# A change to a kernel

A Trainium2 kernel in Tile. Each change is traced through the code before it is run; then its result is given, and at the end why.

## The inputs

From the reference program:

~~~python
kernel_name = 'mk_seq_postln_d4_jaxref_r8_31d799'
~~~

The reference program's inputs, by name, type and shape:

~~~text
L0_attn_x: float32 [8, 256, 256]
L0_attn_wq: float32 [256, 256]
L0_attn_wk: float32 [256, 64]
L0_attn_wv: float32 [256, 64]
L0_attn_wo: float32 [256, 256]
L0_ffn_gate_w: float32 [32, 256]
L0_ffn_gate_bias: float32 [32]
L0_ffn_fc1_w: float32 [128, 256]
L0_ffn_fc2_w: float32 [256, 128]
L0_ffn_w1: float32 [32, 128, 128]
L0_ffn_w2: float32 [32, 128, 128]
L0_ffn_shared_up_w: float32 [512, 256]
L0_ffn_shared_down_w: float32 [256, 512]
L1_attn_Wq: float32 [2048, 256]
L1_attn_Wk: float32 [2048, 256]
L1_attn_Wv: float32 [2048, 256]
L1_attn_Wo: float32 [256, 2048]
L1_attn_gq: float32 [128]
L1_attn_gk: float32 [128]
L1_ffn_w_router: float32 [256, 128]
L1_ffn_w_gate: float32 [256, 1024]
L1_ffn_w_up: float32 [256, 1024]
L1_ffn_w_down: float32 [128, 256]
L1_ffn_amplitudes: float32 [128, 8, 2]
L1_ffn_expert_scale: float32 [128]
L1_ffn_shared_w_gate: float32 [256, 256]
L1_ffn_shared_w_up: float32 [256, 256]
L1_ffn_shared_w_down: float32 [256, 256]
L2_attn_Wu: float32 [256, 256]
L2_attn_bu: float32 [256]
L2_attn_Wv: float32 [256, 256]
L2_attn_bv: float32 [256]
L2_attn_Wg1: float32 [64, 256]
L2_attn_bg1: float32 [64]
L2_attn_Wg2: float32 [256, 64]
L2_attn_bg2: float32 [256]
L2_attn_conv_w: float32 [256, 1, 3]
L2_attn_conv_b: float32 [256]
L2_ffn_w_gate: float32 [256, 1024]
L2_ffn_w_up: float32 [256, 1024]
L2_ffn_w_down: float32 [1024, 256]
L3_attn_Wq: float32 [256, 512]
L3_attn_Wk: float32 [256, 128]
L3_attn_Wv: float32 [256, 64]
L3_attn_Wo: float32 [256, 256]
L3_attn_lq1: float32 [16, 16]
L3_attn_lq2: float32 [16, 16]
L3_attn_lk1: float32 [16, 16]
L3_attn_lk2: float32 [16, 16]
L3_attn_rms_w: float32 [16]
L3_ffn_gate: float32 [256, 32]
L3_ffn_gate_up_proj: float32 [32, 256, 192]
L3_ffn_down_proj: float32 [32, 96, 256]
~~~

## The kernel

This version passes the check below. Parts that the changes do not touch are left out, as marked.

~~~python
import math
from contextlib import ExitStack
from functools import partial
import concourse.bass as bass
import concourse.bass_types as bass_types
import concourse.tile as tile
from concourse import mybir
from concourse._compat import with_exitstack
F32 = mybir.dt.float32
BF16 = mybir.dt.bfloat16
I32 = mybir.dt.int32
U32 = mybir.dt.uint32
# ... lines 13 to 15 left out
P = 128
NB = 8
T = 256
D = 256
BLK = 512
NBLK = NB * T // BLK
LN_EPS = 1e-5
NEG = -1e30
LOG_EXP = "natural_log_exp_and_others"
GROUPS = ((0, 4), (4, 4))
GROUPS0 = ((0, 4), (4, 4))
# ... lines 27 to 33 stand in the diff
class Model:
    def __init__(self, ctx, tc, ins, out):
        self.tc, self.nc, self.ins, self.out = tc, tc.nc, ins, out
        nc = self.nc
        self.const = ctx.enter_context(tc.tile_pool(name="const", bufs=1, side="left"))
        self.small = ctx.enter_context(tc.tile_pool(name="small", bufs=4, side="left"))
# ... lines 40 to 45 left out
        self.rows, self.outs = (
            [
                nc.dram_tensor(f"{x}{g}", (n * P, D), F32, kind="Internal").ap()
                for g, n in enumerate(TILES)
# ... lines 50 to 52 left out
        self.lrows, self.louts = (
            [
                nc.dram_tensor(f"{x}{g}", (n * P, d), F32, kind="Internal").ap()
                for g, n in enumerate(TILES0)
# ... lines 57 to 59 left out
        self.left = []
        self.scattering = False
# ... lines 62 to 64 left out
        self.X = [c.tile([P, 2, D], F32, name=f"X{b}", tag=f"X{b}") for b in range(NB)]
# ... lines 66 to 82 left out
    def load_rest(self):
# ... lines 84 to 86 left out
        self.load_x(2, NB)
# ... lines 88 to 96 left out
    def behind(self, *call):
        left, self.left = self.left, [call] if call else []
        for f, *args in left:
            f(*args)
    def after(self, *call):
        self.left.append(call)
# ... lines 103 to 108 left out
    def load(self, pool, name, shape, split=1, eng=None):
        eng = eng or self.nc.sync
        t = pool.tile(list(shape), F32, name=f"w_{name}", tag=f"w_{name}", bufs=1)
        src = self.ins[name]
        if split == 1:
            eng.dma_start(out=t, in_=src)
        else:
            step = shape[1] // split
            for i in range(split):
                s = slice(i * step, (i + 1) * step)
                eng.dma_start(out=t[:, s], in_=src[:, s])
        return t
# ... lines 121 to 147 left out
    def norm(self, b, r):
        self.normed(b, r, *self.moments(r))
        self.norm_done(b)
    def rsqrt_bits(self, out, v, eng):
# ... lines 152 to 158 left out
        for _ in range(3):
# ... lines 160 to 163 left out
    def moments(self, r, by_bits=False):
        nc = self.nc
        st = self.small.tile([P, 2, 6], F32, tag="bnst", name="bnst")
        mv = self.small.tile([P, 2, 2], F32, tag="bnmv", name="bnmv")
        rstd = self.small.tile([P, 2], F32, tag="rstd", name="rstd")
        for t in range(2):
            nc.vector.bn_stats(st[:, t, :], r[:, t, :])
            nc.vector.bn_aggr(mv[:, t, :], st[:, t, :])
        if by_bits:
            v = self.small.tile([P, 4], F32, tag="rs", name="rsv")[:, :2]
            nc.vector.tensor_scalar(v, mv[:, :, 1], LN_EPS, None, ALU.add)
            self.rsqrt_bits(rstd, v, nc.vector)
        else:
            self.rsqrt(rstd, mv[:, :, 1], 1.0, LN_EPS)
        return mv, rstd
# ... lines 179 to 184 left out
    def norm_done(self, b, last=None):
        if self.last if last is None else last:
# ... lines 187 to 194 left out
    def softmax_rows(self, out, logits, n, rows):
# ... lines 196 to 200 left out
        for t in range(rows):
            nc.scalar.activation(
                out[:, t, :n], logits[:, t, :], AF.Exp,
                bias=nm[:, t : t + 1], scale=1.0, accum_out=sm[:, t : t + 1],
# ... lines 205 to 219 left out
    def attn0_load(self, pool):
        return dict(
# ... lines 222 to 224 left out
            wq=self.load(pool, "a0_wq", [P, 2, 512], split=2),
# ... lines 226 to 230 left out
    def attn0(self, w, act, start=False, beside=None, between=()):
# ... lines 232 to 235 left out
        for i in range(2):
            HL = act.tile([P, 2, 4, 32], BF16, tag=f"HL{i}", name=f"HL{i}", bufs=1)
            nc.gpsimd.memset(HL, 0.0)
            HLs.append(HL)
            V = act.tile([P, 4, 4, 32], F32, tag=f"V{i}", name=f"V{i}", bufs=1)
            nc.gpsimd.memset(V, 1.0)
            Vs.append(V)
        qTs, kTs, E, pT = {}, {}, {}, {}
        def project(blk):
# ... lines 245 to 263 left out
            for i, t in enumerate((w["ck"], w["sk"])):
# ... lines 265 to 267 left out
                half.append(x)
# ... lines 269 to 288 left out
        def maxima(b, between=None):
            qT, kT, o = qTs[b // 2], kTs[b // 2], (b % 2) * T
            nm = self.small.tile([P, 2, 4, 4], F32, tag="nm0", name="nm0")
            for qc, h0, n in ((0, 0, 4), (1, 0, 2), (1, 2, 2)):
                nk = (qc + 1) * P
                ps = banks()
                for j in range(n):
                    for s in range(4):
                        r = slice(32 * s, 32 * s + 32)
                        nc.tensor.matmul(
                            ps[s][:, j * nk : (j + 1) * nk],
                            qT[r, h0 + j, o + qc * P : o + qc * P + P],
# ... lines 301 to 305 left out
                for s in range(4):
# ... lines 307 to 311 left out
                    nc.vector.tensor_reduce(
                        nm[:, qc, s, h0 : h0 + n], sc, AX.X, ALU.max, negate=True
# ... lines 314 to 332 left out
        def weights(b):
            qT, kT, o = qTs[b // 2], kTs[b // 2], (b % 2) * T
            for i, (kc, qc) in enumerate(((0, 0), (0, 1), (1, 1))):
# ... lines 336 to 360 left out
        def finish(b):
            V, t0 = Vs[(b // 2) % 2], 2 * (b % 2)
            oS = act.tile([P, 2, 4, P], F32, tag="oS", name="oS")
            for qc in range(2):
                o = self.ps("o")
                for kc in range(qc + 1):
                    for s in range(4):
                        nc.tensor.matmul(
                            o[32 * s : 32 * s + 32, :], V[:, t0 + kc, s, :],
# ... lines 370 to 374 left out
            att = act.tile([P, 2, D], F32, tag="att", name="att")
            for qc in range(2):
# ... lines 377 to 383 left out
                nc.vector.tensor_tensor(
                    att[:, qc, :].rearrange("p (s h d) -> p h s d", s=4, h=4),
# ... lines 386 to 391 left out
            for t in range(2):
                for c in range(2):
                    nc.tensor.transpose(
                        pt[:, c, t * P : (t + 1) * P], att[:, t, c * P : (c + 1) * P], self.ident
# ... lines 396 to 407 left out
            self.normed(b, r, *self.moments(r))
            yield
        zero = act.tile([P, 2, D], F32, tag="att", name="zero").rearrange("p t d -> p (t d)")
        zero = zero[:, : 3 * ROW0].rearrange("p (n d) -> p n d", n=3)
        nc.gpsimd.memset(zero, 0.0)
        for rows, tiles in zip(self.lrows, TILES0):
# ... lines 414 to 419 left out
        ends, ahead, sorting = [], [], []
        def step(queue):
            while queue:
                if next(queue[0], queue) is not queue:
                    return
                queue.pop(0)
        def fill(k, n):
            if k in (0, 2):
                for x in ends[-1:]:
                    next(x)
            if k == 0 and len(ends) > 1:
                next(ends.pop(0))
            for _ in range(n):
                step(ahead)
            if k in (3, 5):
                for x in ends[-1:]:
                    next(x)
            step(sorting)
            step(sorting)
        for _ in project(0):
            pass
        prev = maxima(0)
        for _ in range(3):
            next(prev)
        next(prev, None)
        spread(0)
        for b in range(NB):
            nxt = None
            if (b == 0 or b % 2 == 1) and (b + 3) // 2 < NBLK:
                ahead.append(project((b + 3) // 2))
            if b + 1 < NB:
# ... lines 451 to 453 left out
            if b == 0:
                steps = (3, 1, 1, 1, 1, 2)
            elif b % 2 == 1 and b < NB - 3:
                steps = (0, 2, 0, 1, 1, 1)
            elif b < NB - 3:
                steps = (0, 1, 0, 1, 1, 1)
            else:
                steps = (0, 1, 1, 1, 1, 1)
            if b == NB - 3:
                ahead.extend(between)
            mine = weights(b)
            for i in range(3):
                if nxt is not None:
                    next(nxt)
                if b > 1 and i == 1:
                    self.norm_done(b - 2)
                    if beside and b == NB - 3:
                        sorting.append(beside)
                fill(2 * i, steps[2 * i])
                next(mine)
                if i == 2 and nxt is not None:
                    next(nxt, None)
                fill(2 * i + 1, steps[2 * i + 1])
            ends.append(finish(b))
        for k in (0, 2, 3, 5):
            fill(k, 1)
            if k == 2:
                self.norm_done(NB - 2)
        next(ends.pop(0))
        while ahead:
            step(ahead)
            step(sorting)
    def attn3_load(self, pool, keep):
        wo = self.load(keep, "a3_wo", [P, 2, D])
        rms = self.load(keep, "a3_rms_w", [P, 1])
        l = pool.tile([P, 4, 256], F32, name="w_l", tag="w_l")
        for i, x in enumerate(("lq1", "lk1", "lq2", "lk2")):
            self.nc.sync.dma_start(out=l[:, i, :], in_=self.ins[f"a3_{x}"].to_broadcast([P, 256]))
        return dict(
            l=l,
            wkv=self.load(pool, "a3_wkv", [P, 2, 192]),
            wq=self.load(pool, "a3_wq", [P, 2, 512], split=2),
            wo=wo,
            rope=self.load(pool, "c_rope3", [P, 2, 4, 32]),
# ... lines 498 to 509 stand in the diff
        bank_o, bank_x = self.ps("o"), self.ps("o")
        def project(b):
            if start:
                self.transpose_x(b)
# ... lines 514 to 517 left out
            def rotated(name, x, i, bufs):
                halves = []
                for j, part in enumerate("cs"):
                    y = act.tile(list(x.shape), F32, tag=name + part, name=name, bufs=bufs)
                    tab = w["rope"][:, i, 2 * (name == "k") + j, :]
                    tab = tab.unsqueeze(len(tab.shape) - 1).to_broadcast(list(x.shape))
                    nc.vector.tensor_tensor(y, x, tab, ALU.mult)
                    halves.append(y)
# ... lines 526 to 549 left out
            for t in range(2):
# ... lines 551 to 556 left out
                qs.append(rotated("q", ps.rearrange("p (s d) -> p s d", d=32), t, 2))
# ... lines 558 to 564 left out
            for a in range(2):
                nc.scalar.activation(kT[:, a, :], ps, AF.Copy, scale=w["half"][:, a : a + 1])
# ... lines 567 to 576 left out
        class Unit:
            def __init__(u, b, qc, h0):
                u.b, u.qc, u.h0 = b, qc, h0
                u.nh = 2 - qc
                u.nk = (qc + 1) * P
            def scores(u, i):
                qT, kT = qTs[u.b], kTs[u.b]
                nk, nj = u.nk, 2 * u.nh
                if i == 0:
                    u.nm = self.small.tile([P, 4, nj], F32, tag="nm3", name="nm3")
                    u.sums = self.small.tile([P, 4, u.nh, 2], F32, tag="sums", name="sums")
                    e = act.tile([P, 4, 512], F32, tag="e", name="e", bufs=4)
                    u.e = e.rearrange("p s (h a k) -> p s h a k", h=u.nh, a=2)
                two = slice(2 * i, 2 * i + 2)
                ps = self.psum_as.tile([P, 2, 512], F32, tag="pair", name="ps_pair")
                sc = ps.rearrange("p s (j k) -> p s j k", j=nj)
                e = u.e[:, two].rearrange("p s h a k -> p s (h a) k")
                sums = u.sums[:, two].rearrange("p s h a -> p s (h a)")
                for h in range(u.nh):
                    for s in range(2):
                        r = slice(64 * i + 32 * s, 64 * i + 32 * s + 32)
                        nc.tensor.matmul(
                            sc[:, s, 2 * h : 2 * h + 2, :],
                            qT[r, u.h0 + h, u.qc * P : u.qc * P + P],
                            kT[r, :, :nk],
                            start=(h == 0), stop=False,
                        )
                for s in range(2):
                    nc.tensor.matmul(
                        sc[:, s, :, nk - P :], self.identb, self.maskA[:, :nj, :],
                        start=False, stop=True,
                    )
                yield
                nm = u.nm[:, two]
                nc.vector.tensor_reduce(nm, sc, AX.X, ALU.max, negate=True)
                for s in range(2):
                    for j in range(nj):
                        nc.scalar.activation(
                            e[:, s, j, :], sc[:, s, j, :], AF.Exp,
                            bias=nm[:, s, j : j + 1], scale=1.0,
                            accum_out=sums[:, s, j : j + 1],
                        )
                yield
            def factors(u):
                g = nc.gpsimd
                u.r = self.small.tile([P, 4, u.nh, 2], F32, tag="r3", name="r3")
                nc.vector.reciprocal(u.r, u.sums)
                c = self.small.tile([P, 4, u.nh], F32, tag="c3", name="c3")
                g.tensor_tensor(c, u.sums[:, :, :, 0], u.r[:, :, :, 1], ALU.mult)
                g.tensor_tensor(c, c, nlam[:, :, u.h0 : u.h0 + u.nh], ALU.mult)
                for i in range(2):
                    diag = u.e[:, 2 * i : 2 * i + 2, :, 0, u.nk - P :]
                    g.affine_select(
                        diag, diag, pattern=[[0, 2], [0, u.nh], [-1, P]],
                        compare_op=ALU.is_ge, fill=NEG, base=0, channel_multiplier=1,
                    )
# ... lines 633 to 638 stand in the diff
                    u.mx = self.small.tile([P, 4, u.nh], F32, tag="nmd", name="nmd")
                    u.less = [
                        act.tile([P, 2, u.nh], F32, tag="less", name="less", bufs=4)
                        for _ in range(2)
                    ]
                for s in (2 * i, 2 * i + 1):
                    for h in range(u.nh):
                        d = u.e[:, s, h, 0, :]
                        nc.vector.tensor_tensor_reduce(
                            out=d, in0=d, in1=u.e[:, s, h, 1, :],
# ... lines 649 to 655 stand in the diff
                if i == 0:
                    u.p = []
                ps = self.ps("t").rearrange("p (s c q) -> p s c q", s=2, c=2)
                less = u.less[i].unsqueeze(3).to_broadcast([P, 2, u.nh, P])
                for first in (True, False):
                    for s in range(2):
                        for c in range(2):
                            if not first:
                                x = less[:, s, c % u.nh, :]
                            elif u.qc == 0:
                                x = u.e[:, 2 * i + s, c, 0, :]
                            else:
                                x = u.e[:, 2 * i + s, 0, 0, c * P : (c + 1) * P]
                            nc.tensor.matmul(
                                ps[:, s, c, :], x, self.ident, is_transpose=True,
                                start=(first and s == 0 and c == 0),
                                stop=(not first and s == 1 and c == 1),
                            )
                p = act.tile([P, 2, 2, P], F32, tag="p", name="p", bufs=4)
                nc.scalar.activation(
                    p.rearrange("p s c q -> p (s c q)"),
                    ps.rearrange("p s c q -> p (s c q)"), AF.Exp,
                )
                u.p += [p[:, 0], p[:, 1]]
            def values(u):
                V = Vs[u.b % 3]
                o = bank_o.rearrange("p (h q) -> p h q", h=4)
                for c in range(1 + u.qc):
                    for s in range(4):
                        out = o[32 * s : 32 * s + 32, u.h0 : u.h0 + u.nh, :]
                        x = u.p[s] if u.qc == 0 else u.p[s][:, c : c + 1, :]
                        nc.tensor.matmul(
                            out, V[:, c, s, :], x, start=(c == 0), stop=(c == u.qc)
                        )
                if u.h0 + u.nh == 4:
# ... lines 691 to 696 stand in the diff
                squares[b] = []
            att = atts[b]
            pt = bank_x.rearrange("p (h s d) -> p h s d", h=4, s=4)
            for h in range(4):
                nc.tensor.transpose(
                    pt[:, h].rearrange("p s d -> p (s d)"), oSs[b, qc][:, h, :], self.ident
                )
            ri = self.small.tile([P, 4, 4], F32, tag="ri0", name="ri0")
            nc.vector.reciprocal(ri, pt[:, :, :, 16])
            nc.vector.tensor_tensor(
                att[:, qc, :].rearrange("p (s h d) -> p h s d", s=4, h=4),
                pt[:, :, :, 0:16],
                ri.unsqueeze(3).to_broadcast([P, 4, 4, 16]),
# ... lines 710 to 716 stand in the diff
                gather(b, 1)
                yield
            att, sqs = atts[b], squares[b]
            ms = self.small.tile([P, 2, 16], F32, tag="ms", name="ms")
            for qc in range(2):
# ... lines 722 to 732 stand in the diff
            g.tensor_tensor(ms, ms, rr, ALU.mult)
            g.tensor_scalar(ms, ms, -0.5, 1.5, ALU.mult, ALU.add)
            g.tensor_tensor(rr, rr, ms, ALU.mult)
            for qc in range(2):
                av = att[:, qc, :].rearrange("p (h d) -> p h d", d=16)
# ... lines 738 to 742 left out
            for t in range(2):
                for c in range(2):
                    nc.tensor.transpose(
                        pt[:, c, t * P : (t + 1) * P], att[:, t, c * P : (c + 1) * P], self.ident
                    )
            aT = keep.tile([P, 2, T], F32, tag="aT", name="aT", bufs=1)
# ... lines 749 to 751 left out
            for t in range(2):
                for c in range(2):
                    nc.tensor.matmul(
                        y[:, t, :], aT[:, c, t * P : (t + 1) * P], wo[:, c, :],
# ... lines 756 to 768 stand in the diff
        def step(queue, n=1):
            while n and queue:
                if next(queue[0], StopIteration) is StopIteration:
                    queue.pop(0)
                else:
                    n -= 1
        for _ in project(0):
            pass
        e = []
        l = w["l"]
        for i in range(2):
            pr = l[:, 2 * i, :]
            nc.vector.tensor_tensor(pr, pr, l[:, 2 * i + 1, :], ALU.mult)
            sm = act.tile([P, 16], F32, tag=f"lsm{i}", name="lsm", bufs=1)
            nc.vector.tensor_reduce(sm, pr.rearrange("p (h d) -> p h d", d=16), AX.X, ALU.add)
# ... lines 784 to 790 stand in the diff
        wo = w["wo"]
        nc.vector.tensor_scalar(wo, wo, w["rms"], 1.0 - lam_init, ALU.mult, ALU.mult)
# ... lines 793 to 809 stand in the diff
                if i == 1 and at(1):
                    at(1).factors()
                if at(2):
                    at(2).differences(i)
                if i == 0:
                    if n % 6 != 1:
                        step(projections)
                    step(self.late)
                    step(others)
                    continue
                if at(4):
                    at(4).values()
                step(ends)
                b, back = divmod(n - 8, len(units) // NB)
                if b >= 0 and back == 0:
                    gather(b, 0)
# ... lines 826 to 835 stand in the diff
        nc.gpsimd.tensor_copy(behind, w["behind"])
        ones = act.tile([P, P], BF16, tag="r_ones", name="r_ones", bufs=1)
        nc.gpsimd.memset(ones, 1.0)
        fi = act.tile([P, n, K], F32, tag="r_fi", name="r_fi", bufs=1)
# ... lines 840 to 852 left out
        count, rank = (
            self.ps(tag)[:, : n * E].rearrange("p (t e) -> p t e", e=E) for _ in range(2)
# ... lines 855 to 864 left out
        slot = upto
        nc.vector.tensor_tensor(slot, rank, upto, ALU.add)
        yield
        tiles = act.tile([P, E], F32, tag="r_tiles", name="r_tiles", bufs=1)
        ends = act.tile([P, E], F32, tag="r_ends", name="r_ends", bufs=1)
        nc.vector.tensor_scalar(ti, ti, 7, None, ALU.arith_shift_right)
        nc.vector.tensor_copy(tiles, ti)
        nc.vector.tensor_tensor_scan(ends, self.one32[:, :E], tiles, 0.0, ALU.mult, ALU.add)
        base = act.tile([P, E], F32, tag="r_base", name="r_base", bufs=1)
        nc.vector.tensor_tensor(base, ends, tiles, ALU.subtract)
# ... lines 875 to 886 left out
        slots = keep.tile([P, n, K], U32, tag=f"{name}_slots", name="r_slots", bufs=1)
        nc.vector.tensor_copy(slots, fs.rearrange("p k t -> p t k"))
        yield
        return one, slots, ends
    def tile_experts(self, w, act, keep, name, ends, tag="t"):
        nc, E = self.nc, ends.shape[1]
        past = act.tile([P, E], F32, tag="r_past", name="r_past", bufs=1)
        nc.vector.tensor_scalar(past, ends, w["iota"][:, 32:33], None, ALU.is_le)
# ... lines 895 to 901 left out
        expert = keep.tile([1, P], I32, tag=f"{name}_te", name="r_te", bufs=1)
# ... lines 903 to 916 left out
    def ffn0_load(self, pool, keep):
        return dict(
            gate_fc1=self.load(pool, "f0_gate_fc1", [P, 2, 32 + P]),
            bias=self.load_row(pool, "f0_bias", 32),
            w1=self.load(pool, "f0_w1", [P, 32, P], split=4),
            behind=self.load(pool, "c_behind", [P, P]),
            iota=self.load(pool, "c_iota", [P, 33]),
            up=self.load(pool, "f0_up", [P, 2, 512]),
            down=self.load(pool, "f0_down", [P, 4, D]),
            fc2=self.load(keep, "f0_fc2", [P, D]),
        )
    def ffn0_sort(self, w, g, act, keep, tag="a"):
# ... lines 929 to 934 left out
        lat = keep.tile([P, n, 2, ROW0], F32, tag="lat", name="lat", bufs=1)
# ... lines 936 to 972 left out
        one, slots, ends = yield from self.place(
            w, act, keep, f"f0{g}", idx[:, :, 0:2], n, E=4, tag=tag
# ... lines 975 to 984 left out
        expert = yield from self.tile_experts(w, act, keep, f"f0{g}", ends, tag=tag)
# ... lines 986 to 1012 left out
    def ffn0_shared(self, w, blk, act, tags=("hs", "relu"), bufs=2, banks="as"):
# ... lines 1014 to 1016 left out
        for m in range(4):
            pu = self.ps(banks[m % len(banks)])
            for c in range(2):
                nc.tensor.matmul(
                    pu, w["up"][:, c, m * P : (m + 1) * P], xT[:, c, :],
# ... lines 1022 to 1027 left out
        for i in range(2):
            y = self.ps("o").rearrange("p (t d) -> p t d", t=2)
            for t in range(2):
                cols = slice((2 * i + t) * P, (2 * i + t + 1) * P)
                for m in range(4):
                    nc.tensor.matmul(
                        y[:, t, :], hs[:, m, cols], w["down"][:, m, :],
# ... lines 1035 to 1041 left out
    def ffn0_experts(self, w1, w2, g, act):
        nc = self.nc
        rows, outs, expert = self.lrows[g], self.louts[g], self.sorted0[g][1]
        tiles = TILES0[g]
# ... lines 1046 to 1055 left out
        def turn(j):
# ... lines 1057 to 1068 left out
        def up(s):
# ... lines 1070 to 1080 left out
        def down(s):
# ... lines 1082 to 1105 left out
        turn(0)
        yield
        for s in range(2 * tiles + 2):
            if s < 2 * tiles:
                up(s)
            if s % 2 == 0 and s // 2 + 1 < tiles:
                turn(s // 2 + 1)
            if s >= 2:
                down(s - 2)
            yield
    def ffn0_combine(self, w, g, keep):
        nc = self.nc
        first, n = GROUPS0[g]
        slots, _ = self.sorted0[g]
        ys = {}
        for t in range(2 * n + 1):
            if t < 2 * n:
                ys[t] = keep.tile([P, 2, P], F32, tag="yk", name="yk", bufs=3)
# ... lines 1124 to 1130 left out
            if i < 0:
                continue
            acc = keep.tile([P, P], F32, tag="acc", name="acc", bufs=2)
# ... lines 1134 to 1138 left out
            yT = keep.tile([P, P], F32, tag=f"yT{i % 2}", name="yT", bufs=1)
# ... lines 1140 to 1142 left out
            if i % 2 == 1:
# ... lines 1144 to 1148 left out
                m = self.moments(r)
# ... lines 1150 to 1156 left out
    def ffn0(self, w, act, keep, temp, sort, then, start=False):
        w2 = self.load(act, "f0_w2", [P, 32, P], split=4)
        w1, w2 = (x.rearrange("p (g e) f -> p g (e f)", g=4) for x in (w["w1"], w2))
        if start:
            for b in range(NB):
                self.transpose_x(b)
            for blk in range(2):
                for _ in self.ffn0_shared(w, blk, act):
                    pass
            sort = self.ffn0_sort(w, 0, temp, keep)
        tiles = self.ffn0_experts(w1, w2, 0, act)
        for i, _ in enumerate(self.ffn0_shared(w, 2, act)):
            next(sort, None)
            next(sort, None)
            if i == 3 and not start:
                self.norm_done(NB - 1)
            if i == 4:
                for _ in sort:
                    pass
                sort = self.ffn0_sort(w, 1, temp, keep)
                next(tiles)
                then()
            if i == 6:
                next(tiles)
        for _ in tiles:
            next(sort, None)
        for _ in sort:
            pass
        put = self.ffn0_combine(w, 0, keep)
        tiles = self.ffn0_experts(w1, w2, 1, act)
        for i, _ in enumerate(self.ffn0_shared(w, 3, act)):
            next(put, None)
            if i in (3, 5):
                next(tiles)
        for _ in tiles:
            next(put, None)
        for _ in put:
            pass
        return self.ffn0_combine(w, 1, keep)
    def attn1_load(self, pool):
        w = {x: self.load(pool, f"a1_{x}", [P, 2, 2048], split=2) for x in ("wq", "wk", "wv")}
# ... lines 1198 to 1200 left out
    def attn1(self, w, act, beside, then, start=False):
        nc = self.nc
        eps = 1e-5
        w["wo"] = self.load(act, "a1_wo", [P, 16, D], split=2)
        gqk = self.small.tile([P, 1], F32, tag="gqk", name="gqk", bufs=1)
        nc.vector.tensor_tensor(gqk, w["gq"], w["gk"], ALU.mult)
        attTs, ends = {}, []
        class Unit:
# ... lines 1209 to 1224 left out
            def squares(u, ps, out):
                sq = act.tile([P, 4, P], F32, tag="sq", name="sq")
                nc.scalar.activation(sq.rearrange("p h d -> p (h d)"), ps, AF.Square)
                nc.vector.tensor_reduce(out, sq, AX.X, ALU.add)
# ... lines 1229 to 1249 left out
            def values(u, t):
                ps = u.project("wv", t)
                if t == 0:
                    u.V = act.tile([P, 2, 512], F32, tag="V", name="V")
                (nc.vector.tensor_copy if t == 0 else nc.scalar.copy)(u.V[:, t, :], ps)
            def turned(u, x, t):
                pt = self.ps("t").rearrange("p (h t) -> p h t", h=4)
                for j in range(4):
                    nc.tensor.transpose(pt[:, j, :], x[t][:, j, :], self.ident)
                tok = slice(t * P, (t + 1) * P)
                if x is u.q:
                    if t == 0:
                        u.qT = act.tile([P, 4, T], F32, tag="qT", name="qT")
                    nc.vector.tensor_copy(u.qT[:, :, tok], pt)
                else:
                    nc.scalar.mul(u.kT[:, :, tok], pt, gqk)
            def scores(u, qc, h0):
                n = 2 - qc
                n *= 2
                nk = (qc + 1) * P
                if h0 == 0:
                    if qc == 0:
                        u.p, u.sums = {}, {}
                    u.p[qc] = act.tile([P, 4, nk], F32, tag=f"p{qc}", name="p")
                    u.sums[qc] = self.small.tile([P, 4], F32, tag="sums", name="sums")
                sc = self.ps("s").rearrange("p (j k) -> p j k", k=nk)
                for j in range(n):
                    nc.tensor.matmul(
                        sc[:, j, :], u.qT[:, h0 + j, qc * P : (qc + 1) * P],
                        u.kT[:, h0 + j, 0:nk], start=True, stop=True,
                    )
                mx = self.small.tile([P, 4], F32, tag="nm", name="nm")
                for j in range(n):
                    nc.vector.tensor_tensor_reduce(
                        out=u.p[qc][:, h0 + j, :], in0=sc[:, j, :], in1=self.tri[:, 2 * P - nk :],
                        scale=1.0, scalar=2 * NEG, op0=ALU.add, op1=ALU.max,
                        accum_out=mx[:, j : j + 1],
                    )
                nm = self.small.tile([P, 4], F32, tag="nms", name="nms")
                r = u.rq[:, 4 * qc + h0 : 4 * qc + h0 + n]
                nc.vector.scalar_tensor_tensor(
                    nm[:, :n], mx[:, :n], -1.0, r, ALU.mult, ALU.mult
                )
                for j in range(n):
                    nc.scalar.activation(
                        u.p[qc][:, h0 + j, :], u.p[qc][:, h0 + j, :], AF.Exp,
                        bias=nm[:, j : j + 1], scale=r[:, j : j + 1],
                        accum_out=u.sums[qc][:, h0 + j : h0 + j + 1],
                    )
# ... lines 1299 to 1332 left out
        def finish(b):
            y = self.ps("o").rearrange("p (t d) -> p t d", t=2)
            for t in range(2):
                for h in range(16):
                    nc.tensor.matmul(
                        y[:, t, :], attTs[b][:, h, t * P : (t + 1) * P], w["wo"][:, h, :],
                        start=(h == 0), stop=(h == 15),
                    )
            yield
            r = self.residual(b, y)
            m = self.moments(r)
            yield
            self.normed(b, r, *m)
            yield
            self.norm_done(b)
            yield
        def step():
            while ends and next(ends[0], StopIteration) is StopIteration:
                ends.pop(0)
            for _ in range(1):
                if others and next(others[0], StopIteration) is StopIteration:
                    others.pop(0)
                    then()
        others = [beside]
# ... lines 1357 to 1359 left out
        units = [Unit(b, g) for b in range(NB) for g in range(4)]
        for n in range(len(units) + 2):
            def at(back, f, *args):
                if 0 <= n - back < len(units):
                    u = units[n - back]
                    getattr(u, f)(*(getattr(u, a) if a in ("k", "q") else a for a in args))
# ... lines 1366 to 1400 left out
    def ffn1_load(self, pool):
        return dict(
            router=self.load(pool, "f1_router", [P, 2, P]),
            amp=self.load(pool, "f1_amp", [P, 8, 2]),
            scale=self.load_row(pool, "f1_scale", P),
            gate=self.load(pool, "f1_gate", [P, 2, 1024], split=2),
            up=self.load(pool, "f1_up", [P, 2, 1024], split=2),
            down=self.load(pool, "f1_down", [P, D]),
# ... lines 1409 to 1452 left out
    def ffn1(self, w, act, start=False):
        nc = self.nc
        sq = act.tile([P, 8, 2], F32, tag="m_sq", name="m_sq", bufs=1)
# ... lines 1456 to 1463 left out
        if start:
            for b in range(NB):
# ... lines 1466 to 1481 left out
        def routed(blk, W):
            xT = self.xT[blk]
            pm = self.ps("t")
            for t in range(4):
                tok = slice(t * P, (t + 1) * P)
                bs = act.tile([P, 2, 512], F32, tag="bs", name="bs", bufs=3)
                for half in range(2):
                    cols = slice(half * 512, half * 512 + 512)
                    pg, pu = self.ps("a"), self.ps("s")
                    for x, name in ((pg, "gate"), (pu, "up")):
# ... lines 1492 to 1510 left out
                ms.append((blk, t, pm, m))
                if len(ms) > 2:
                    turn()
        def turn():
            blk, t, pm, m = ms.pop(0)
# ... lines 1516 to 1520 left out
            for i in range(2):
                y = self.ps("o").rearrange("p (t d) -> p t d", t=2)
                for t in range(2):
                    tt = 2 * i + t
                    nc.tensor.matmul(y[:, t, :], mT[:, tt, :], w["down"], start=True, stop=False)
# ... lines 1526 to 1541 left out
        while ms:
            turn()
# ... lines 1544 to 1557 left out
    def attn2(self, w, act, start=False):
# ... lines 1559 to 1561 left out
        for rows, tiles in zip(self.rows, TILES):
# ... lines 1563 to 1569 left out
        for i in range(2):
            hT = act.tile([65, BLK], F32, tag=f"hT{i}", name="hT", bufs=1)
            nc.vector.memset(hT[64:65, :], 1.0)
            hTs.append(hT)
        bu = w["bu"].unsqueeze(1).to_broadcast([P, 2, D])
        for blk in range(NBLK):
# ... lines 1576 to 1585 left out
            nc.scalar.activation(hT[:64, :], ph[:64, :], AF.Relu, bias=w["bg1"], scale=1.0)
# ... lines 1587 to 1604 left out
            for r in range(2):
# ... lines 1606 to 1613 left out
                nc.scalar.activation(gT, pg, AF.Sigmoid, bias=w["bg2"][:, r : r + 1], scale=1.0)
# ... lines 1615 to 1657 left out
    def ffn2_load(self, pool):
        return dict(
            gate=self.load(pool, "f2_gate", [P, 2, 1024], split=2),
            up=self.load(pool, "f2_up", [P, 2, 1024], split=2),
            down=self.load(pool, "f2_down", [P, 8, D], split=2),
        )
    def ffn2(self, w, act, start=False):
        nc = self.nc
        H, A, ys = {}, {}, {}
        def products(n, j):
# ... lines 1668 to 1675 left out
            for x, name in ((pg, "gate"), (pu, "up")):
# ... lines 1677 to 1684 left out
        def choose(n):
# ... lines 1686 to 1688 left out
            at = {p: i for i, p in enumerate([(0, 1), (0, 2), (1, 3), (2, 3), (0, 3), (1, 2)])}
            b = {p: c[:, i, :] for p, i in at.items()}
# ... lines 1691 to 1704 left out
            for j, (x, op, least) in enumerate((
# ... lines 1706 to 1711 left out
        def outputs(n, i):
# ... lines 1713 to 1716 left out
            for t in range(2):
                tok = slice((2 * i + t) * P, (2 * i + t + 1) * P)
                for m in range(4 * half, 4 * half + 4):
                    nc.tensor.matmul(
                        y[:, t, :], H[blk][:, m, tok], w["down"][:, m, :],
                        start=(m == 0 and t == 0), stop=(m == 7 and t == 1),
                    )
        def finish(blk):
            bs = (2 * blk, 2 * blk + 1)
            rs = [self.residual(b, ys[blk, i]) for i, b in enumerate(bs)]
            yield
            ms = []
            for b, r in zip(bs, rs):
                ms.append(self.moments(r))
                if b == bs[1]:
                    self.normed(bs[0], rs[0], *ms[0])
                yield
            self.normed(bs[1], rs[1], *ms[1])
            yield
            for b in bs:
                self.norm_done(b)
                yield
        if start:
            for b in range(NB):
                self.transpose_x(b)
        ends, n_all = [], 2 * NBLK
        chosen = iter(())
        for n in range(n_all + 1):
            for j in range(4):
                if n < n_all:
                    products(n, j)
                next(chosen, None)
                while ends and next(ends[0], StopIteration) is StopIteration:
                    ends.pop(0)
            if n < n_all:
                chosen = choose(n)
                for _ in range(2):
                    next(chosen)
            if n:
                for i in range(2):
                    outputs(n - 1, i)
                if n % 2 == 0:
                    ends.append(finish(n // 2 - 1))
        next(ends[-1])
        if self.last:
            for x in ends:
                for _ in x:
                    pass
        else:
            self.late = ends
    def ffn3_load(self, pool):
        return dict(
# ... lines 1769 to 1771 left out
            gup=self.load(pool, "f3_gup", [P, 32, 2, 192], split=8),
        )
    def ffn3_sort(self, w, g, act, each=1):
        nc = self.nc
        first, n = GROUPS[g]
# ... lines 1777 to 1799 left out
        one, slots, ends = yield from self.place(w, act, self.const, f"f3{g}", idx[:, :, 0:4], n)
# ... lines 1801 to 1803 left out
        next(rows)
        expert = yield from self.tile_experts(w, act, self.const, f"f3{g}", ends)
# ... lines 1806 to 1813 left out
        self.scattering = True
        yield
        for i, _ in enumerate(rows):
            if i % each == each - 1:
                yield
        self.scattering = False
    def ffn3_experts(self, w, g, act):
        nc = self.nc
        rows, outs, expert, tiles = self.rows[g], self.outs[g], self.sorted[g][2], TILES[g]
# ... lines 1823 to 1833 left out
        def turn(j):
# ... lines 1835 to 1841 left out
        def up(j):
# ... lines 1843 to 1857 left out
        def turn_back(j):
            pt = self.ps("s")[:96, :P]
            nc.tensor.transpose(pt, h[j], self.ident)
            hT[j] = act.tile([96, P], F32, tag="hT", name="hT", bufs=LAG)
            nc.scalar.copy(hT[j], pt)
        def down(j):
            ps = self.ps("o")[:, :D]
            nc.tensor.matmul(
                ps, hT[j], self.down[:, bass.ds(er[j], 1), :].rearrange("p o d -> p (o d)"),
# ... lines 1867 to 1873 left out
            if i == 2 or j == tiles - 1:
                nc.sync.dma_start(
                    out=outs[(j - i) * P : (j + 1) * P].rearrange("(n p) d -> p n d", p=P),
                    in_=y[:, : i + 1],
# ... lines 1878 to 1890 stand in the diff
            yield
    def ffn3_combine(self, g, act, ahead):
        nc = self.nc
        first, n = GROUPS[g]
        wt, slots, _ = self.sorted[g]
        ys, rs = {}, {}
        for t in range(2 * n + ahead):
# ... lines 1898 to 1915 left out
                yield
            if i >= 0 and i % 2 == 1:
                m = self.moments(rs[b], g == 1 and i < 2 * n - 1)
                yield
# ... lines 1920 to 1945 stand in the diff
                next(put, None)
        for _ in put:
            pass
        for _ in self.ffn3_combine(1, act, 1):
            pass
@with_exitstack
def tile_layers(ctx: ExitStack, tc: tile.TileContext, ins, out, phases):
    m = Model(ctx, tc, ins, out)
    sides = ("left", "right")
    stack = {}
    keeps, kept = {}, {}
    def open_weights(i):
        s = ExitStack()
        load = getattr(m, phases[i] + "_load")
        args = []
        if phases[i] in ("ffn0", "attn3"):
            keeps[i] = ExitStack()
            kept[i] = keeps[i].enter_context(
                tc.tile_pool(name=f"keep{i}", bufs=1, side=sides[i % 2])
            )
            args = [kept[i]]
# ... lines 1967 to 1971 left out
        stack[i] = (s, load(pool, *args))
    open_weights(0)
    m.load_rest()
    left = []
    for i, name in enumerate(phases):
        m.last = i == len(phases) - 1
        with tc.tile_pool(name=f"act{i}", bufs=2, side=sides[i % 2]) as act:
            if not m.last and name not in ("ffn0", "attn1"):
                open_weights(i + 1)
            w, start = stack[i][1], i == 0
            engines = COMPUTE | {mybir.EngineType.SP} if name == "ffn0" else COMPUTE
            with tc.manual_schedule(engines=engines) if name in MANUAL else ExitStack():
                if name == "attn0":
                    beside, between = None, []
                    if not m.last:
                        wn = stack[i + 1][1]
                        left = beside = m.ffn0_sort(wn, 0, m.temp, kept[i + 1], "t")
# ... lines 1989 to 1992 left out
                    m.attn0(w, act, start, beside, between)
                elif name == "ffn0":
                    then = partial(open_weights, i + 1) if not m.last else list
                    left = m.ffn0(w, act, kept[i], m.temp, left, then, start=start)
                elif name == "attn1":
                    def then(i=i):
                        keeps[i - 1].close()
                        open_weights(i + 1)
                    m.attn1(w, act, left, then, start=start)
# ... lines 2002 to 2015 stand in the diff
        stack[i][0].close()
def lay_out(i):
    import numpy as np
    def tiles(a):
# ... lines 2020 to 2022 left out
    L0, L1, L2, L3 = (
        {k[3:]: np.asarray(v) for k, v in i.items() if k.startswith(f"L{n}_")} for n in range(4)
    )
    o = {"x": L0["attn_x"]}
    turn = (np.arange(16) + 8) % 16
    q = L0["attn_wq"].reshape(D, 4, 4, 16).transpose(0, 2, 1, 3)
    k = L0["attn_wk"].reshape(D, 4, 16)
    o["a0_wq"] = tiles(np.concatenate([q, q[..., turn]], axis=3).reshape(D, -1))
    o["a0_wk"] = tiles(
        np.stack([k, k, k[..., turn], k[..., turn]], 2)
# ... lines 2033 to 2066 left out
    for x in ("gate", "up"):
# ... lines 2068 to 2078 left out
    o["f3_down"] = L3["ffn_down_proj"].transpose(1, 0, 2)
# ... lines 2080 to 2099 left out
    o["c_rope3"] = (
        np.stack([c * f(0.25), s * f(0.25), c, s], 1).reshape(2, P, 4, 32).transpose(1, 0, 2, 3)
# ... lines 2102 to 2104 left out
def kernel(**inputs):
# ... lines 2106 to 2115 left out
    out = nc.dram_tensor("out_x", (NB, T, D), F32, kind="ExternalOutput").ap()
# ... lines 2117 to 2120 left out
~~~

## The check

Each version is built for the chip and then run in the instruction-level simulator with its race detector on. The run must end, and the outputs must be finite and agree with the reference within bounds. A version can fail by a data race, a semaphore race, a deadlock, NaN or inf, wrong values, a read of memory that it has not written, or a refusal by the build. The simulator fills memory that was never written with NaN and refuses most reads of bytes that still belong to an earlier tile. Tile gives a tile its slot at its first write; tiles of one tag take their slots in the order in which the code first writes them, while other ready work may be reordered; a deadlock over slots is found when the kernel is built.

## Change 1, to the kernel above

~~~diff
--- before.py
+++ after.py
@@ -27,7 +27,7 @@
 TILES = [(n * T * 4 + 32 * (P - 1)) // P for _, n in GROUPS]
 TILES0 = [(n * T * 2 + 4 * (P - 1)) // P for _, n in GROUPS0]
 ROW0 = P + 8
-LAG = 8
+LAG = 4
 COMPUTE = {getattr(mybir.EngineType, x) for x in ("PE", "DVE", "Activation", "Pool")}
 MANUAL = ("attn0", "ffn0", "attn1", "ffn2", "attn3", "ffn3")
 PHASES = ("attn0", "ffn0", "attn1", "ffn1", "attn2", "ffn2", "attn3", "ffn3")
@@ -498,12 +498,12 @@
             half=self.load(pool, "c_half3", [P, 2]),
             rms=rms,
         )
-    def attn3(self, w, act, keep, start=False, beside=None):
+    def attn3(self, w, act, keep, start=False, sort=None):
         nc = self.nc
         lam_init = 0.8 - 0.6 * math.exp(-0.3 * 0)
         Vs = []
         for i in range(3):
-            V = act.tile([P, 2, 4, 32], F32, tag=f"V{i}", name=f"V{i}", bufs=1)
+            V = keep.tile([P, 2, 4, 32], F32, tag=f"V{i}", name=f"V{i}", bufs=1)
             nc.gpsimd.memset(V, 1.0)
             Vs.append(V)
         qTs, kTs, oSs, atts, squares = {}, {}, {}, {}, {}
@@ -633,6 +633,9 @@
                     for s in (2 * i, 2 * i + 1):
                         for h in range(u.nh):
                             x = u.e[:, s, h, 1, :]
+                            if u is units[-1] and s % 2:
+                                nc.scalar.activation(x, x, AF.Copy, scale=c[:, s, h : h + 1])
+                                continue
                             g.tensor_scalar(x, x, c[:, s, h : h + 1], 1.0, ALU.mult, ALU.mult)
             def differences(u, i):
                 if i == 0:
@@ -649,7 +652,7 @@
                             scale=u.r[:, s, h, 0:1], scalar=2 * NEG,
                             op0=ALU.add, op1=ALU.max, accum_out=u.mx[:, s, h : h + 1],
                         )
-                nc.gpsimd.tensor_scalar(
+                (nc.vector if u.b == NB - 1 else nc.gpsimd).tensor_scalar(
                     u.less[i], u.mx[:, 2 * i : 2 * i + 2], -1.0, 1.0, ALU.mult, ALU.mult
                 )
             def turned(u, i):
@@ -691,6 +694,8 @@
                     oS = keep.tile([P, 4, P], F32, tag=f"oS{u.qc}", name="oS", bufs=1)
                     nc.scalar.copy(oS, o)
                     oSs[u.b, u.qc] = oS
+        def beside(b):
+            return nc.vector if b >= NB - 3 else nc.gpsimd
         def gather(b, qc):
             if qc == 0:
                 atts[b] = keep.tile([P, 2, D], F32, tag="att", name="att", bufs=1)
@@ -710,7 +715,7 @@
                 ALU.mult,
             )
             sq = keep.tile([P, D], F32, tag="asq", name="asq", bufs=2)
-            nc.gpsimd.tensor_tensor(sq, att[:, qc, :], att[:, qc, :], ALU.mult)
+            beside(b).tensor_tensor(sq, att[:, qc, :], att[:, qc, :], ALU.mult)
             squares[b].append(sq)
         def finish(b):
             if b == NB - 1:
@@ -722,11 +727,9 @@
                 nc.vector.tensor_reduce(
                     ms[:, qc, :], sqs[qc].rearrange("p (h d) -> p h d", d=16), AX.X, ALU.add
                 )
-            g = nc.gpsimd
+            g = beside(b)
             g.tensor_scalar(ms, ms, 1.0 / 16.0, 1e-8, ALU.mult, ALU.add)
             rr = self.small.tile([P, 2, 16], F32, tag="rr", name="rr")
-            if b == NB - 1:
-                nc.scalar.preload_act_table_set(LOG_EXP)
             nc.scalar.activation(rr, ms, AF.Ln)
             nc.scalar.activation(rr, rr, AF.Exp, scale=-0.5)
             g.tensor_tensor(ms, ms, rr, ALU.mult)
@@ -756,13 +759,13 @@
                         start=(c == 0), stop=(c == 1),
                     )
             r = self.residual(b, y)
-            m = self.moments(r)
+            m = self.moments(r, b == NB - 1)
             yield
             self.normed(b, r, *m)
             yield
             self.norm_done(b, last=False)
-            if beside and b == GROUPS[0][1] - 1:
-                others.append(beside(keep))
+            if sort and b == GROUPS[0][1] - 1:
+                others.append(sort(keep))
             yield
         others = []
         projections, ends = [], []
@@ -784,7 +787,7 @@
             nc.scalar.activation(sm, sm, AF.Exp)
             e.append(sm)
         nc.scalar.preload_act_table_set(LOG_EXP)
-        nlam = act.tile([P, 4, 4], F32, tag="nlam", name="nlam", bufs=1)
+        nlam = keep.tile([P, 4, 4], F32, tag="nlam", name="nlam", bufs=1)
         nl = nlam.rearrange("p s h -> p (s h)")
         nc.vector.tensor_tensor(nl, e[1], e[0], ALU.subtract)
         nc.vector.tensor_scalar(nl, nl, -lam_init, None, ALU.add)
@@ -793,17 +796,16 @@
         units = [
             Unit(b, qc, h0) for b in range(NB) for qc in range(2) for h0 in range(0, 4, 2 - qc)
         ]
-        for n in range(len(units) + 4):
+        for n, u in enumerate(units):
             def at(back):
-                return units[n - back] if 0 <= n - back < len(units) else None
-            u = at(0)
-            if u and u.qc == 0 and u.h0 == 0:
+                return units[n - back] if n >= back else None
+            if u.qc == 0 and u.h0 == 0:
                 step(projections, 100)
                 if u.b + 1 < NB:
                     projections.append(project(u.b + 1))
             for i in range(2):
-                soft = u.scores(i) if u else iter(())
-                next(soft, None)
+                soft = u.scores(i)
+                next(soft)
                 if at(3):
                     at(3).turned(i)
                 next(soft, None)
@@ -826,10 +828,24 @@
                 if b >= 0 and back == 2:
                     gather(b, 1)
                     ends.append(finish(b))
-                step(others, 1 if self.scattering else 2)
+                step(others, 1 if self.scattering and u.b < NB - 1 else 2)
+        units[-1].factors()
+        for k in range(3):
+            if k < 2:
+                for i in range(2):
+                    units[k - 2].differences(i)
+            for i in range(2):
+                units[k - 3].turned(i)
+            units[k - 4].values()
+            step(ends)
+            step(others)
+        gather(NB - 1, 0)
+        ends.append(finish(NB - 1))
+        units[-1].values()
+        while ends:
+            step(ends)
+            step(others)
         step(others, 100)
-        ends.append(finish(NB - 1))
-        return ends + others
     def place(self, w, act, keep, name, idx, n, E=32, tag="t"):
         nc, K = self.nc, idx.shape[2]
         behind = act.tile([P, P], BF16, tag="r_behind", name="r_behind", bufs=1)
@@ -1878,13 +1894,8 @@
                 )
         for j in (0, 3, 6):
             fetch(j)
-        if self.down is None:
-            self.down = self.load(act, "f3_down", [96, 32, D], split=8)
-            lag = LAG
-        else:
-            lag = 4
-        steps = ((0, turn), (1, up), (2, turn_back), (lag, down))
-        for j in range(tiles + lag):
+        steps = ((0, turn), (1, up), (2, turn_back), (LAG, down))
+        for j in range(tiles + LAG):
             for i, f in steps:
                 if 0 <= j - i < tiles:
                     f(j - i)
@@ -1920,26 +1931,21 @@
                 self.normed(b, rs[b], *m)
                 self.norm_done(b)
                 yield
-    def ffn3(self, w, act, left, start=False):
-        self.down = None
+    def ffn3(self, w, act, start=False):
+        self.down = self.load(act, "f3_down", [96, 32, D], split=8)
         if start:
             for b in range(NB):
                 self.transpose_x(b)
-            left = [self.ffn3_sort(w, 0, act)]
         if 0 not in self.sorted:
-            for x in left:
-                for _ in x:
-                    pass
-            left = []
-        left = list(left) + [self.ffn3_sort(w, 1, act)]
-        for j, _ in enumerate(self.ffn3_experts(w, 0, act)):
-            if len(left) > 1 and j % 3 != 2:
-                continue
-            while left and next(left[0], StopIteration) is StopIteration:
-                left.pop(0)
-        for x in left:
-            for _ in x:
+            for _ in self.ffn3_sort(w, 0, act):
                 pass
+        sort = self.ffn3_sort(w, 1, act)
+        next(sort)
+        for _ in self.ffn3_experts(w, 0, act):
+            for _ in range(1 if self.scattering else 2):
+                next(sort, None)
+        for _ in sort:
+            pass
         put = self.ffn3_combine(0, act, 2)
         for j, _ in enumerate(self.ffn3_experts(w, 1, act)):
             if j >= 8:
@@ -2002,14 +2008,12 @@
                 elif name == "attn3":
                     m.pairs.close()
                     m.open_pairs()
-                    beside = None
-                    if not m.last:
-                        beside = partial(m.ffn3_sort, stack[i + 1][1], 0)
-                    left = m.attn3(w, act, kept[i], start=start, beside=beside)
+                    sort = None if m.last else partial(m.ffn3_sort, stack[i + 1][1], 0)
+                    m.attn3(w, act, kept[i], start=start, sort=sort)
                     m.pairs.close()
                     m.open_pairs()
                 elif name == "ffn3":
-                    m.ffn3(w, act, left, start=start)
+                    m.ffn3(w, act, start=start)
                     keeps[i - 1].close()
                 else:
                     getattr(m, name)(w, act, start=start)
~~~

### Trace

1. Hunks in order.
- `LAG = 4`: alters `bufs=LAG` of tag `hT` and the lag of `down`.
- `attn3` signature: `beside` becomes `sort`; `V0..V2` move from `act` to `keep`.
- `factors`: the last unit's odd `s` is scaled by ScalarE.
- `differences`: `less` goes to VectorE for b = 7.
- new local `beside(b)`; `sq` and the `g` of `finish` go to VectorE for b >= 5; one table preload removed.
- `moments(r, b == NB - 1)`.
- `nlam` moves to `keep`.
- the unit loop is cut to 48 trips, with a written-out tail; nothing is returned.
- `ffn3_experts`: one lag, no load. `ffn3`: loads `f3_down` first, and the sort is stepped differently. The caller follows.

2. `LAG`. Are four `hT` slots enough? Trip m runs `turn(m)`, `up(m-1)`, `turn_back(m-2)`, `down(m-4)`. At m = 6, `hT[4]` needs the slot of `hT[0]`, which `down(0)` read at m = 4. Live at once: m-4, m-3, m-2, which is three. At the end, trip tiles+3 runs `down(tiles-1)`, and `range(tiles + LAG)` includes it. The old group 1 already ran with lag 4, so expert indices and row buffers in the left-out lines are held no longer than before. Any left-out use of `LAG` as a buffer count cannot be checked here.

3. `V` and `nlam` in `keep`. Who writes them? The same `memset(V, 1.0)` and `tensor_tensor(nl, ...)` write them first, in the same places. Do the tags collide with others in `keep`? Printed tags there are `w_a3_wo`, `w_a3_rms_w`, `oS0`, `oS1`, `att`, `asq`, `aT`, and the sort's `r_*`; none is `V0` or `nlam`. Lifetime becomes longer, never shorter: `keeps[i - 1].close()` follows `m.ffn3`. Size: 3 x 1024 + 64 = 3136 bytes leave `act6` and enter `keep6`, so attn3's own total does not move. ffn2 and ffn3 carry the 3136 bytes more, while ffn3 loses 4 x 512 = 2048 bytes of `hT`. The totals of those phases cannot be formed from the printed lines, and the growth is small.

4. `factors` on ScalarE. `nc.scalar.activation(x, x, AF.Copy, scale=c[:, s, h : h + 1])`: is it legal? `x` is SBUF, fp32, in place; the scale is a `[P, 1]` pointer operand, as `w["half"][:, a : a + 1]` is with the same function. `c` is written by two `g.tensor_tensor` calls earlier in the same function, and Tile orders ScalarE after GpSimd there. Is the value the same? The old op computes x * c * 1.0, the new one x * c + 0. The `continue` skips only the GpSimd form. `units` is bound before any call. The Trainium skill's ScalarE page lists copy among the functions present in every table set, so no wrong table is read.

5. `differences` and `beside(b)`. `less` is made from `u.mx` with -1.0 and 1.0; both are SBUF tiles starting at partition 0. `sq` multiplies `att[:, qc, :]` by itself, so both inputs share a quadrant, and the Trainium skill's VectorE hang, which needs two SBUF inputs in different quadrants, does not arise. The `ms` arithmetic is `tensor_scalar` and `tensor_tensor` in fp32, plain on VectorE. Lines 738 to 742 are left out, but the visible `av` suggests no more than elementwise work. Does the name `beside` clash? The function is local, and the old test on it has become `if sort and b == GROUPS[0][1] - 1`. Cross-engine order between `Ln`/`Exp` and the vector ops is Tile's.

6. The preload removed before `Ln`. Does correctness need it? Per the Trainium skill, a compiler pass puts a load before every activation that needs one; the preload is a matter of time only.

7. `moments(r, True)` for b = 7. `v` is written by `tensor_scalar(v, mv[:, :, 1], LN_EPS, ...)` before `rsqrt_bits(rstd, v, nc.vector)` reads it; `rstd` is its output. `ffn3_combine` already calls this path for g = 1, with three refining rounds. The body is partly left out; its constants are not seen.

8. The loop. Six units per batch, 48 in all. n = 0: `scores(0)`, and every `at(k)` for k >= 1 is None and guarded, `at(3)` included. n = 20: turned 17, factors 19, differences 18, values 16. n = 47: scores 47, turned 44, factors 46, differences 45, values 43. So the tail owes factors 47, differences 46 and 47, turned 45 to 47, values 44 to 47.

9. The tail. `units[-1].factors()` is 47. k = 0: differences 46, turned 45, values 44. k = 1: differences 47, turned 46, values 45. k = 2: `units[-1]` turned 47, `units[-2]` values 46. Then `units[-1].values()`. All owed calls occur once. Is any negative index a wrong wrap? `k - 2` is used only for k < 2, and `k - 3`, `k - 4` stay at or below -1.

10. Slots in the tail. Tag `less`, 4: differences 46 runs before turned 45, so 45 and 46 hold four; differences 47 needs 45's, freed by turned 45 at k = 0. Tag `p`, 4: turned 45 needs 43's, read by values 43 at n = 47; turned 46 needs 44's, read by values 44 at k = 0; turned 47 needs 45's, read at k = 1. Tag `e` gets no new tile. No cycle.

11. Is `bank_x` or the single `att` slot taken too soon by `gather(7, 0)`? `finish(6)` is appended at n = 46. It is stepped at n = 47 and k = 0, 1, 2: four steps. Formerly these were n = 47, 48, 49, 50, and then `gather(7, 0)` at n = 50; the count is the same. `oSs[7, 0]` comes from values 43 at n = 47, before it. `oSs[7, 1]` comes from `units[-1].values()`, before `while ends` lets `finish(7)` call `gather(b, 1)`. Closed by the order of these two lines.

12. The group 0 sort. It enters `others` in `finish(3)`, about n = 32, and gets two or three steps a trip, then the tail's, then `step(others, 100)`. Could more than 100 steps remain, leaving rows unscattered? Eight token tiles with K = 4 give about 32 scatters beside a few yields; the exact count is left out, but 100 is ample.

13. `ffn3`. `self.down` is loaded into `act` under tag `w_f3_down` before any `down`; `[96, 32, D]` takes 32 KiB, as before, in the same pool. All of `finish(0..7)` has ended, so `next(sort)` for group 1 reads finished batches. The sort gets two steps per experts trip, one while scattering; the old code stepped it singly between the same kinds of trips, so its gaps are a subset. `for _ in sort` finishes it before `ffn3_combine(0)` and experts 1. `bank_o` and `bank_x` have their last accesses inside attn3, so `ps("o")` in `down` gets a slot although the lag fell from 8 to 4.

14. Weighing. No fault was found. The riskiest access is `gather(NB - 1, 0)` into the one `att` slot while `finish(6)` is unfinished; the four steps ahead of it close it. What remains is space for 3136 bytes in unseen totals and hidden lines of `rsqrt_bits`. The forecast is a pass.

Verdict before the run: it passes the check (chance of passing: 85 in 100).

### Result

The version passed the check. It also gave the right result on a Trainium2 chip.

## Why change 1 passed

A near version deadlocked:

~~~text
DeadlockException: Deadlock detected!
Tile att_18809 (needed by I-18816, InstTensorTensor from kernel.py::711) is waiting for a slot of tag 'att' (without tag= or offset=, a tile's tag is its name) of pool 'keep6' (bufs=1); all of that tag's slots are held by att_18492.
If the tiles on a line above must be live at the same time, raise bufs= for their tag or give some of them another tag.
  line 2121, in kernel: with tile.TileContext(nc) as tc:
~~~

From that version to this one:

~~~diff
--- before.py
+++ after.py
@@ -831,6 +831,4 @@
                 step(others, 1 if self.scattering and u.b < NB - 1 else 2)
         units[-1].factors()
-        gather(NB - 1, 0)
-        ends.append(finish(NB - 1))
         for k in range(3):
             if k < 2:
@@ -842,4 +840,6 @@
             step(ends)
             step(others)
+        gather(NB - 1, 0)
+        ends.append(finish(NB - 1))
         units[-1].values()
         while ends:
~~~

The tail could most easily have broken at `gather(NB - 1, 0)`. It takes a new tile of tag `att` from `keep` with `bufs=1`, and batch 6's tile holds that slot until the transposes in `finish(6)` have read it.

`finish(6)` is queued at n = 46. It is stepped once at n = 47 and three times by `step(ends)` in the `for k in range(3)` loop. Only then does `gather(NB - 1, 0)` run, so four steps precede it. The old loop also gave four, at n = 47 to 50.

The near version called `gather` before that loop, after one step. The message names the wait: `att_18809`, needed by an `InstTensorTensor`, waits for the only slot, held by `att_18492`. Counted from the hunk headers, line 711 is the multiply in `gather` that writes `att[:, qc, :]`. Only the place of batch 7's `gather` and `finish` differs from the version that passed, so the holder is batch 6's tile. attn3 is in `MANUAL`, so the compute engines keep code order. The rest of `finish(6)`, with the remaining readers of batch 6's tile, is then issued after the write that waits for them, and those readers stand behind it directly or through work they depend on; lines 738 to 742 are left out, so which one blocks first is not seen.

Rule, from the code and the message: with one slot under a manual schedule, issue the old tile's last reader before the new tile's first write.

The trace in hindsight. Step 11 decided it: it names the single `att` slot and counts four steps of `finish(6)` before `gather(7, 0)`, and the recount agrees. The near version's deadlock confirms that this order matters.

Step 13 has one false phrase, "its gaps are a subset": `next(sort)` runs before the first trip of `ffn3_experts`, a place where the old code took no step of that sort.

Step 5 guessed at left-out lines from `av`, step 7 rested on unseen constants of `rsqrt_bits`, step 12 guessed that 100 steps suffice, and step 3 left the space totals open. The pass settles these for this version in the check, and the chip run gave the right result too.

To carry over. When a software-pipelined loop's tail is written out by hand under a manual schedule, count the steps the previous batch's generator gets before the next first write to a `bufs=1` tag, and check that its last read of the old tile comes earlier in the code.
